# A change to a kernel

A Trainium2 kernel in raw Bass. Each change is traced through the code before it is run; then its result is given, and at the end why.

## The inputs

From the reference program:

~~~python
kernel_name = 'mk_decoder_preln_d2_seqx_r8_8f3ab1'
~~~

The reference program's inputs, by name, type and shape:

~~~text
x: float32 [32, 128, 128]
ctx_1024: float32 [32, 77, 128]
L0_attn_W_attn: float32 [128, 384]
L0_attn_b_attn: float32 [384]
L0_attn_W_proj: float32 [128, 128]
L0_attn_b_proj: float32 [128]
L0_xattn_ln1_w: float32 [128]
L0_xattn_ln1_b: float32 [128]
L0_xattn_ln2_w: float32 [128]
L0_xattn_ln2_b: float32 [128]
L0_xattn_Wq: float32 [128, 1024]
L0_xattn_Wkv: float32 [128, 2048]
L0_xattn_Wo: float32 [1024, 128]
L0_ffn_w_gate: float32 [384, 128]
L0_ffn_w_up: float32 [384, 128]
L0_ffn_w_down: float32 [128, 384]
L1_attn_w_qkv: float32 [384, 128]
L1_attn_w_out: float32 [128, 128]
L1_attn_b_out: float32 [128]
L1_xattn_Wq: float32 [128, 128]
L1_xattn_bq: float32 [128]
L1_xattn_Wkv: float32 [128, 256]
L1_xattn_bkv: float32 [256]
L1_xattn_Wproj: float32 [128, 128]
L1_xattn_bproj: float32 [128]
L1_ffn_gate_w: float32 [64, 128]
L1_ffn_gate_bias: float32 [64]
L1_ffn_eg_w: float32 [64, 64, 128]
L1_ffn_eu_w: float32 [64, 64, 128]
L1_ffn_ed_w: float32 [64, 128, 64]
L1_ffn_sg_w: float32 [128, 128]
L1_ffn_su_w: float32 [128, 128]
L1_ffn_sd_w: float32 [128, 128]
~~~

## The kernel

This version passes the check below. Parts that the changes do not touch are left out, as marked.

~~~python
from contextlib import ExitStack
import concourse.bass as bass
import numpy as np
from concourse import mybir
F32 = mybir.dt.float32
BF16 = mybir.dt.bfloat16
F32R = mybir.dt.float32r
I16 = mybir.dt.int16
U16 = mybir.dt.uint16
ALU = mybir.AluOpType
ACT = mybir.ActivationFunctionType
AX = mybir.AxisListType
B, T, C, L = 32, 128, 128, 77
H, D = 16, 8
HC, NC = 4, 4
# ... lines 16 to 21 left out
def wait(engine, semaphore, value):
    if isinstance(semaphore, Count):
        semaphore, value = semaphore.semaphore, value + semaphore.before
    if not isinstance(value, int) or value > 0:
        engine.wait_ge(semaphore, value)
# ... lines 27 to 36 left out
class Attention:
    def __init__(self, keys, cross, paired, first_value, split_weights, measures_context, causal, mask, wq, wk, wv, wo, bq, bk, bv, base):
        self.keys, self.cross, self.first_value, self.split_weights = keys, cross, first_value, split_weights
        self.paired, self.ahead = paired, 8 if paired else 6
# ... lines 41 to 45 left out
        self.q_rows = self.k_rows = self.ones = None
        self.s = self.earlier = self.later = None
    def queries(self, b, c):
# ... lines 49 to 57 left out
    def maxima(self, b):
        if self.paired:
            return self.q_pack[DATA:128, b // 2 % RING, :, b % 2, :]
        return self.q_pack[DATA:128, b % SLOTS, :, :]
    def wait_loaded(self, engine, b):
        if self.paired:
            wait(engine, self.s.loaded[b // 2 % SLOTS], 80 * (b // 2 // SLOTS) + 80)
        else:
            wait(engine, self.s.loaded[b % SLOTS], 80 * (b // SLOTS) + 80)
class Count:
    def __init__(self, semaphore, before):
        self.semaphore, self.before = semaphore, before
class AttentionSemaphores:
# ... lines 71 to 74 left out
    def __init__(self, sem, stage):
# ... lines 76 to 82 left out
        self.queries = count("queries", B)
        self.keys = count("keys", B)
        self.query_lows = count("query_lows", B)
        self.key_lows = count("key_lows", B)
        self.packed = count("packed", 48 * B)
        self.loaded = [Count(sem[f"loaded{k}"], (0, 20 * B, 30 * B)[stage]) for k in range(SLOTS)]
        self.valued = count("valued", B)
        self.values = count("values", B)
        self.widened = count("widened", B)
        self.scores = count("scores", NC * B)
        self.maxed = count("maxed", NC * B)
        self.max_t = count("max_t", B)
        self.max_s = count("max_s", B)
        self.scores_t = count("scores_t", NC * B)
# ... lines 97 to 106 left out
        self.updated = count("updated", B)
        self.measured = count("measured", B)
# ... lines 109 to 114 stand in the diff
DATA = HC * FED
SUM = D
def place(a, b):
    if not isinstance(b, int) or 0 <= b < B:
        return a, b
    if b >= B and a.later is not None:
# ... lines 121 to 124 left out
def over_sequences(body):
    for b in range(B):
        body(b, b % SLOTS)
# ... lines 128 to 131 left out
def attention_tensor(pe, nc, m, a, tail=None, in_gap=None):
    def transpose_inputs(a, q, v, maxima_before):
        s = a.s
        wait(pe, s.normed, q + 2)
        wait(pe, s.values, q)
        wait(pe, s.max_s, maxima_before)
        for k in range(2):
            last = nc.tensor.transpose(m.front[:, 128 * k:128 * k + 128], m.xn[:, k, :], m.ident[:])
        if a.cross:
            wait(pe, s.keys, q)
# ... lines 142 to 145 left out
    def ask(a, q):
        wait(pe, a.s.inputs_t, q + 2)
        wait(pe, a.s.keys, q)
        nc.tensor.matmul(m.asked[:, 0:256], a.wq, m.xt[:], start=True, stop=True)
    def key(a, q):
        n = 2 * a.columns
        nc.tensor.matmul(m.asked[:, 256:256 + n], a.wk, m.ct[:, 0:n] if a.cross else m.xt[:], start=True, stop=True)\
            .then_inc(a.s.keyed.semaphore, 2)
    def value(a, q, maxima_before):
        wait(pe, a.s.values, q)
        wait(pe, a.s.max_s, maxima_before)
# ... lines 157 to 165 left out
    def scores(a, b, u, c):
# ... lines 167 to 173 left out
        nc.tensor.matmul(bank.rearrange("p (h k) -> p h k", h=HC), a.queries(b, c)[0:DATA], a.keys_of_heads(b, c)[0:DATA],
                         start=a.mask is None, stop=True)\
            .then_inc(s.scores.semaphore, 1)
    def transpose_maxima(a, b, values_before):
        wait(pe, a.s.maxed, NC * b + NC)
        wait(pe, a.s.values, values_before)
        nc.tensor.matmul(m.front[DATA:128, 0:128], m.nmx[:, b % 2].rearrange("p h k c -> p (h k c)").bitcast(F32), m.ident[:],
                         start=True, stop=True)\
            .then_inc(a.s.max_t.semaphore, 1)
    def scores_t(a, b, u, c):
        s, j = a.s, NC * b + c
        if c == 0:
            wait(pe, s.max_s, b + 1)
        wait(pe, s.exped, j - 1)
        bank = m.flip[c % 2]
        for h in range(HC):
            last = nc.tensor.matmul(bank[0:a.keys, 128 * h:128 * h + 128], a.keys_of_head(b, c, h),
                                    a.queries(b, c), start=True, stop=True)
        last.then_inc(s.scores_t.semaphore, 1)
# ... lines 193 to 203 left out
    def transpose_sums(a, b):
        wait(pe, a.s.sums_s, b + 1)
        wait(pe, a.s.updated, b)
# ... lines 207 to 215 left out
    def body(b, u):
        before, front = place(a, b - 1), place(a, b - u % 2 + a.ahead)
        maxima_before = b + 2 - (B if front and front[0] is not a else 0)
        for c in range(NC):
# ... lines 220 to 247 left out
            if c == 3 and place(a, b + 2):
                owner, n = place(a, b + 2)
                done = b - u % 2 + a.ahead + 2 * (u % 2)
                transpose_maxima(owner, n, min(done, B) if isinstance(b, int) and a.later is None else done if owner is a else done - B)
            if tail is not None and isinstance(b, int):
                tail(b, c)
    def front(q, v, maxima_before):
        transpose_inputs(a, q, v, maxima_before)
# ... lines 256 to 261 stand in the diff
        front(2, 1, 0)
        pe.wait_ge(m.s.masks, m.masks_in)
        for c in range(NC):
            scores(a, 0, 0, c)
        transpose_maxima(a, 0, 4)
        front(4, 0, 1)
# ... lines 268 to 273 left out
        pe.wait_ge(m.s.sloped, 16 * SLOTS + 16)
# ... lines 275 to 284 left out
def attention_scalar(act, nc, m, a, rest_roots=None, tail=None, in_gap=None):
    def copy_inputs(a, q):
        wait(act, a.s.transposed, q + 2)
        wait(act, a.s.valued, q)
        if a.cross:
            nc.scalar.copy(m.ct[:, 0:2 * a.columns].rearrange("p (k t) -> p k t", k=2),
                           m.asked[:, 0:256].rearrange("p (k t) -> p k t", k=2)[:, :, 0:a.columns])
        nc.scalar.copy(m.xt[:], m.front[:, 0:256]).then_inc(a.s.inputs_t.semaphore, 2)
    def query(a, q, high):
        if high:
            nc.scalar.activation(m.q_hi[:], m.asked[:, 0:256], ACT.Identity, bias=a.bq, scale=float(D) ** -0.5)\
                .then_inc(a.s.queries.semaphore, 2)
        else:
            wait(act, a.s.keyed, q + 2)
            wait(act, a.s.packed, 48 * q)
            nc.scalar.activation(m.q_lo[:], m.asked[:, 0:256], ACT.Identity, bias=a.bq, scale=float(D) ** -0.5)
    def key(a, q, high):
        n = 2 * a.columns
        if high:
            nc.scalar.activation(m.k_hi[:, 0:n], m.asked[:, 256:256 + n], ACT.Identity, bias=a.bk, scale=1.0)\
                .then_inc(a.s.keys.semaphore, 2)
        else:
            nc.scalar.activation(m.k_lo[:, 0:n], m.asked[:, 256:256 + n], ACT.Identity, bias=a.bk, scale=1.0)
    def copy_maxima(a, b):
        wait(act, a.s.max_t, b + 1)
        nc.scalar.copy(a.maxima(b), m.front[DATA:128, 0:128].unsqueeze(1).broadcast_to([128 - DATA, NC, T]))\
            .then_inc(a.s.max_s.semaphore, 1)
    def exponentials(a, b, c):
        s, j = a.s, NC * b + c
        wait(act, s.scores_t, j + 1)
        wait(act, s.weighted, j - NC + 1)
        nc.scalar.activation(m.pt[0:a.keys, c, :, :].rearrange("p h t -> p (h t)"), m.flip[c % 2][0:a.keys, :],
                             ACT.Exp).then_inc(s.exped.semaphore, 1)
# ... lines 318 to 326 left out
    def body(b, u):
        before, front = place(a, b - 1), place(a, b - u % 2 + a.ahead)
        for c in range(NC):
            exponentials(a, b, c)
# ... lines 331 to 339 stand in the diff
                copy_inputs(*front)
            if c == 0 and u % 2 == 1 and front:
                query(*front, high=False)
            if c == 1 and u % 2 == 1 and front:
                query(*front, high=True)
                key(*front, high=False)
            if c == 2 and u % 2 == 1 and front:
                key(*front, high=True)
            if c == 3 and before:
# ... lines 349 to 361 stand in the diff
                copy_maxima(a, q // 2 - 1)
    over_sequences(body)
    if a.later is None:
        copy_sums(a, B - 1)
        if in_gap is not None:
# ... lines 367 to 370 left out
def attention_vector(dve, nc, m, a, link, rest_statistics=None, rest_norms=None, tail=None, in_gap=None):
    def normalise(a, q):
        wait(dve, a.s.transposed, q)
        for k in range(2):
            last = nc.vector.tensor_scalar(m.xn[:, k, :], tok(m.x, q + k), one(m.rstd, q + k), one(m.shift, q + k),
                                           ALU.mult, ALU.add)
        last.then_inc(a.s.normed.semaphore, 2)
    def values(a, q):
        wait(dve, a.s.valued, q + 2)
        if a.first_value:
            dst = m.v0[:, q:q + 2] if isinstance(q, int) else m.v0[:, bass.ds(q, 2)]
            nc.vector.tensor_copy(dst, m.front[:, 128:130])
        nc.vector.tensor_copy(two(a.v_store, q)[0:a.keys], m.front[0:a.keys, 256:512]).then_inc(a.s.values.semaphore, 2)
    def maxima(a, b, c):
        s, j = a.s, NC * b + c
        wait(dve, s.scores, j + 1)
        if c == 0:
            wait(dve, s.max_t, b - 1)
        nc.vector.tensor_reduce(m.nmx[:, b % 2, :, 0, c],
                                m.score[c % 2][:, 0:HC * a.columns].rearrange("p (h k) -> p h k", h=HC)[:, :, 0:a.keys],
                                AX.X, ALU.max, negate=True).then_inc(s.maxed.semaphore, 1)
    def heads_out(a, b):
# ... lines 393 to 398 left out
        nc.vector.tensor_tensor(m.o[:].rearrange("p (h d) -> p h d", d=D), sums[:, :, 0:D],
                                m.rs[:].unsqueeze(2).broadcast_to([128, H, D]), ALU.mult).then_inc(s.heads_out.semaphore, 1)
    def update(a, b):
        wait(dve, a.s.projected_out, b + 1)
        wait(dve, a.s.based, b + 1)
        nc.vector.tensor_tensor(tok(m.x, b), m.back[:, 128:256], tok(m.x, b), ALU.add)\
            .then_inc(a.s.updated.semaphore, 1)
    def statistics(a, b):
        wait(dve, a.s.updated, b + 1)
        nc.vector.bn_stats(m.stats[:, b, :] if isinstance(b, int) else
                           m.stats[:, bass.ds(b, 1), :].rearrange("p a k -> p (a k)"), tok(m.x, b))\
            .then_inc(a.s.measured.semaphore, 1)
    def context_statistics(b):
        dve.wait_ge(m.s.ctx_in, 16 * SLOTS)
        nc.vector.bn_stats(m.cstats[0:L, b, :] if isinstance(b, int) else
                           m.cstats[0:L, bass.ds(b, 1), :].rearrange("p a k -> p (a k)"),
                           tok(m.ctx, b)[0:L]).then_inc(m.s.stats, 1)
    def body(b, u):
        for c in range(NC):
# ... lines 418 to 420 left out
            if c == 1 and a.measures_context and exists(b - SLOTS):
                context_statistics(b - SLOTS)
            if c == 3 and a.measures_context and isinstance(b, int) and b >= B - SLOTS:
                context_statistics(b)
            if c == 1 and a.later is not None and isinstance(b, int) and b == B - a.ahead - 4:
# ... lines 426 to 437 stand in the diff
                normalise(*place(a, b + a.ahead + 2))
            if c == 1 and u % 2 == 1 and place(a, b - 1 + a.ahead):
                values(*place(a, b - 1 + a.ahead))
            if c < NC - 1 and place(a, b + 2):
                maxima(*place(a, b + 2), c + 1)
            elif c == NC - 1 and place(a, b + 3):
# ... lines 444 to 449 stand in the diff
        normalise(a, 2)
        if rest_statistics is not None:
            rest_statistics()
        values(a, 0)
        normalise(a, 4)
        if rest_norms is not None:
# ... lines 456 to 468 left out
    if a.later is None:
# ... lines 470 to 476 left out
        wait(dve, a.s.measured, B)
def attention_pool(pool, nc, m, a, fill_later=None, tail=None):
# ... lines 479 to 483 left out
    def query_lows(a, q):
        wait(pool, a.s.queries, q + 2)
        nc.gpsimd.tensor_tensor(m.q_lo[:], m.q_lo[:], m.q_hi[:].bitcast(F32), ALU.subtract)\
            .then_inc(a.s.query_lows.semaphore, 2)
    def key_lows(a, q):
        wait(pool, a.s.keys, q + 2)
        n = 2 * a.columns
        nc.gpsimd.tensor_tensor(m.k_lo[:, 0:n], m.k_lo[:, 0:n], m.k_hi[:, 0:n].bitcast(F32), ALU.subtract)\
            .then_inc(a.s.key_lows.semaphore, 2)
    def widen_values(a, b, u):
        wait(pool, a.s.values, b + 1)
        wait(pool, a.s.weighted, NC * (b - 1))
        nc.gpsimd.tensor_copy(m.vx[0:a.keys, u % 2, :, 0:D],
                              tok(a.v_store, b)[0:a.keys].rearrange("p (h d) -> p h d", d=D)).then_inc(a.s.widened.semaphore, 1)
# ... lines 498 to 502 left out
    def body(b, u):
# ... lines 504 to 533 left out
def attention_sync(sp, m, a, load_context=None, load_experts=None, load_more=None):
    def save(a, places, v):
        for src, rows, part in places:
            view = src[:] if src in (m.q_lo, m.k_lo) else src[:].bitcast(F32)
            sp.dma_start(rows[v, :, PART * part:PART * part + PART].rearrange("j r c t -> (r c) j t"),
                         view[:, 0:rows.shape[-1]]).then_inc(a.s.packed.semaphore, 16)
    def save_queries(a, q):
        v = q // 2 % 2
        wait(sp, a.s.query_lows, q + 2)
        if a.paired and q >= SLOTS:
            a.wait_loaded(sp, q - SLOTS)
        elif q == SLOTS:
            a.wait_loaded(sp, 0)
            a.wait_loaded(sp, 1)
        save(a, ((m.q_hi, a.q_rows, 0), (m.q_lo, a.q_rows, 1), (m.q_hi, a.q_rows, 2)), v)
    def save_keys(a, q):
        wait(sp, a.s.key_lows, q + 2)
        save(a, ((m.k_hi, a.k_rows, 0), (m.k_hi, a.k_rows, 1), (m.k_lo, a.k_rows, 2)), q // 2 % 2)
    def load_rows(a, b):
        s, u, v = a.s, b % SLOTS, b // 2 % 2
        wait(sp, s.packed, 96 * (b // 2) + 96)
        wait(sp, s.scores_t, NC * (b - SLOTS) + NC)
        at = 128 * (b % 2)
        sp.dma_start(a.q_pack[0:DATA, u, :, :].bitcast(F32),
                     a.q_rows[v].rearrange("j r c t -> (j r) c t")[:, :, at:at + 128]).then_inc(s.loaded[u].semaphore, 16)
        for j in range(HC):
            sp.dma_start(a.k_diag[FED * j:FED * j + FED, u, j, :, :].bitcast(F32),
                         a.k_rows[v, j, :, :, at:at + a.columns]).then_inc(s.loaded[u].semaphore, 16)
    def load_pair(a, p):
        s = a.s
        wait(sp, s.packed, 96 * p + 96)
        wait(sp, s.scores_t, NC * 2 * (p - RING + 1))
        sp.dma_start(a.q_pack[0:DATA, p % RING, :, :, :].rearrange("r c k t -> r (c k t)").bitcast(F32),
                     a.q_rows[p % 2].rearrange("j r c t -> (j r) (c t)")).then_inc(s.loaded[p % SLOTS].semaphore, 16)
        for j in range(HC):
            sp.dma_start(a.k_diag[FED * j:FED * j + FED, p % RING, j, :, :].bitcast(F32), a.k_rows[p % 2, j])\
                .then_inc(s.loaded[p % SLOTS].semaphore, 16)
    def body(b, u):
# ... lines 572 to 581 left out
    def by_sequences(b):
        if place(a, b + SLOTS):
            load_rows(*place(a, b + SLOTS))
        if b % 2 == 1 and place(a, b - 1 + a.ahead):
            save_queries(*place(a, b - 1 + a.ahead))
            save_keys(*place(a, b - 1 + a.ahead))
    def by_pairs(b):
        if b % 2 == 1 and place(a, b + a.ahead + 1) and place(a, b + a.ahead + 1)[0].cross:
            load_context(place(a, b + a.ahead + 1)[1])
        if b % 2 == 0 and place(a, b - 2 + a.ahead):
            save_queries(*place(a, b - 2 + a.ahead))
            save_keys(*place(a, b - 2 + a.ahead))
# ... lines 594 to 612 stand in the diff
    pool.wait_ge(s.raw[u], 16 + 8 * (k - u))
    nc.gpsimd.tensor_copy(m.w_hi[:, :, at], m.raw[:, u, :, :]).then_inc(s.split_hi, 1)
    pool.wait_ge(s.split_hi, k + 1)
    nc.gpsimd.tensor_tensor(m.w_lo[:, :, at], m.raw[:, u, :, :], m.w_hi[:, :, at].bitcast(F32),
                            ALU.subtract).then_inc(s.split, 1)
class WideSemaphores:
    def __init__(self, sem, stage):
# ... lines 620 to 628 left out
        self.queries = sem(f"{stage}_queries")
        self.scores = sem(f"{stage}_scores")
# ... lines 631 to 641 left out
        self.updated = sem(f"{stage}_updated")
        self.scaled = sem(f"{stage}_scaled")
        self.summed = sem(f"{stage}_summed")
        self.measured = sem(f"{stage}_measured")
# ... lines 646 to 658 left out
def wide_tensor(pe, nc, m, s, first):
# ... lines 660 to 671 left out
    def transpose_inputs(p, v, k, asked):
        pe.wait_ge(s.latents, 2 * p + 1)
        pe.wait_ge(s.contexts, 2 * p + 1)
        wait(pe, s.queries, asked)
        for part in range(2):
            last = nc.tensor.transpose(m.ask[:, 128 * part:128 * part + 128], m.kv[:, v, k, part, :], m.ident[:])
        last.then_inc(s.transposed, 1)
    def ask(p, v, c):
        wait(pe, s.queries, XC * p + c)
        if c == 0:
            pe.wait_ge(s.inputs_lo, p + 1)
        for h in range(2):
            last = in_parts(m.ask[:, 256 * h:256 * h + 256].rearrange("p (k t) -> p k t", k=2),
                            m.score_hi[:, 2 * c + h, :], m.score_lo[:, 2 * c + h, :],
                            m.kvt_hi[:, v, :, :], m.kvt_lo[:, v, :, :])
        last.then_inc(s.asked, 1)
    def scores(p, v, n):
        j, c, k = STEPS * p + n, n // 2, n % 2
        pe.wait_ge(s.queries, XC * p + c + 1)
        wait(pe, s.exped, j - 1)
        for h in range(2):
            last = nc.tensor.matmul(m.score[k][:, KP * h:KP * h + KW], m.qs[:, c % 2, h, k, :],
                                    m.kvt[:, v, k, 0:KW], start=True, stop=True)
        last.then_inc(s.scores, 1)
# ... lines 696 to 705 left out
    def weigh(p, v, n):
# ... lines 707 to 712 left out
        for part in range(2):
            keys = slice(256 * part, 256 * part + 256)
# ... lines 715 to 733 left out
    def body(p, v):
# ... lines 735 to 780 left out
    def run():
        pe.wait_ge(s.weight_lows, 8)
        pe.wait_ge(m.s.zeros, 6)
        over_pairs(body)
        weigh(PAIRS - 1, 1, STEPS - 1)
        project_out(PAIRS - 1, 1, XC - 1)
        transpose_output(PAIRS - 1, 0)
    return tail, second_scores, run
def wide_scalar(act, nc, m, s):
    def copy_inputs(p, v, k):
        act.wait_ge(s.transposed, 2 * p + k + 1)
        wait(act, s.scores, STEPS * (p - 1))
        nc.scalar.copy(m.kvt_hi[:, v, k, :], m.ask[:, 0:128])
        nc.scalar.copy(m.kvt[:, v, k, :], m.ask[:, 0:256]).then_inc(s.inputs_t, 1)
# ... lines 795 to 816 left out
    def body(p, v):
# ... lines 818 to 855 left out
    def run():
        over_pairs(body)
        copy_heads(PAIRS - 1, 1, XC - 1)
        copy_output(PAIRS - 1)
    return tail, first_exponentials, run
def wide_vector(dve, nc, m, s, first, link):
# ... lines 862 to 867 left out
    def normalise(p, i):
# ... lines 869 to 878 left out
    def maxima(p, v, n):
        j, k = STEPS * p + n, n % 2
        dve.wait_ge(s.scores, j + 1)
        nc.vector.tensor_reduce(m.nmax[:, k, 0:2],
                                m.score[k][:, 0:2 * KP].rearrange("p (h k) -> p h k", h=2)[:, :, 0:KW],
                                AX.X, ALU.max, negate=True).then_inc(s.maxed, 1)
# ... lines 885 to 935 left out
    def body(p, v):
# ... lines 937 to 992 left out
    def run():
# ... lines 994 to 1007 left out
def wide_pool(pool, nc, m, s, first):
# ... lines 1009 to 1041 left out
    def body(p, v):
# ... lines 1043 to 1059 left out
    def run():
        wait(pool, first.scores_t, NC * B)
        inputs(0, 0, 2)
        inputs(0, 0, 3)
        wait(pool, first.weighted, NC * B)
        nc.gpsimd.memset(m.pw[:, :, :, KW:256], 0.0).then_inc(m.s.zeros, 1)
        probabilities(0, 0, 0)
        probabilities(0, 0, 1)
        over_pairs(body)
    return tail, run
FI, FT = 384, 3
GB = 4
G = B // GB
QW, QN = GB * T, G
QMAX, WQMAX, QBLOCK = 32767.0, 7.0, 32
MAGIC = 1.5 * 2.0 ** 23
class FeedForwardSemaphores:
    def __init__(self, sem, stage):
        self.local_max = sem(f"{stage}_local_max")
        self.all_max = sem(f"{stage}_all_max")
        self.scaled = sem(f"{stage}_scaled")
# ... lines 1081 to 1097 left out
        self.updated = sem(f"{stage}_updated")
        self.measured = sem(f"{stage}_measured")
(SX, IX, SU, FU, SG, FG, S2, F2, SO, FO) = range(10)
QUANTISE_STEPS = 16
def quantise_weights(dve, nc, m, n):
    w, at, count = (m.wug, 0, 2 * FT * C // QBLOCK) if n < 8 else (m.wdn, 24, FI // QBLOCK)
    flat, blocks = w[:], w[:].rearrange("p (n k) -> p n k", k=QBLOCK)
# ... lines 1105 to 1123 left out
    else:
        last = nc.vector.tensor_tensor(blocks, blocks, s.unsqueeze(2).broadcast_to(wide), ALU.mult)
    last.then_inc(m.s.quantised, 1)
# ... lines 1127 to 1133 stand in the diff
            .then_inc(s.local_max, 1)
        dve.wait_ge(s.all_max, n + 1)
# ... lines 1136 to 1154 left out
    def group_max(g, t):
        dve.wait_ge(s.copied, 2 * FT * g + FT * (t + 1))
# ... lines 1157 to 1167 left out
    nc.vector.memset(m.tmp[:, 7:8], 0.0).then_inc(s.scaled, 1)
    scale_of(global_max(m.amax[:, 0:G], 2), col(SX), SU)
    nc.vector.tensor_scalar(m.tmp[:, 5:6], col(SG), 1.0 / 65536.0, None, ALU.mult).then_inc(s.scaled, 1)
# ... lines 1171 to 1189 left out
    nc.vector.tensor_scalar(m.tmp[:, 4:5], col(S2), col(SU), None, ALU.mult).then_inc(s.scaled, 1)
# ... lines 1191 to 1201 left out
    dve.wait_ge(s.scaled, 3)
    scale_of(global_max(m.amax[:, 3 * G:4 * G], 4), m.tmp[:, 4:5], SO)
    nc.vector.memset(m.tmp[:, 7:8], 0.0).then_inc(s.scaled, 1)
    def round_hidden(n):
        dve.wait_ge(s.sums, G + n + 1)
        wait(dve, s.hidden_out, n - 1)
        nc.vector.tensor_scalar(m.sig[:, n % 2, :], block(m.gate, n), MAGIC, None, ALU.subtract).then_inc(s.hidden, 1)
    def update(n):
        dve.wait_ge(s.hidden_out, n + 1)
        x = block_x(m, n)
        nc.vector.scalar_tensor_tensor(x, m.bank[n % 4][:], col(SO), x, ALU.mult, ALU.add).then_inc(s.updated, 1)
    def statistics(n):
        dve.wait_ge(s.updated, n + 1)
        for b in range(GB * n, GB * n + GB):
            nc.vector.bn_stats(m.stats[:, b, :], tok(m.x, b)).then_inc(s.measured, 1)
    round_hidden(0)
    for n in range(G):
        if n + 1 < G:
# ... lines 1220 to 1228 stand in the diff
    col = lambda k: m.scal[:, k:k + 1]
    def copy_inputs(g):
        act.wait_ge(s.transposed, g + 1)
        wait(act, s.projected, 2 * FT * (g - 1))
        nc.scalar.activation(m.rqt[:, g % 2, :], m.bank[6][:], ACT.Identity, bias=m.magic[:, 1:2]).then_inc(s.rounded_t, 1)
    def copies(g):
        for t in range(2 * FT):
            act.wait_ge(s.projected, 2 * FT * g + t + 1)
            at = g * BW + t % FT * QW
            nc.scalar.copy((m.up if t < FT else m.gate)[:, at:at + QW], m.bank[t][:]).then_inc(s.copied, 1)
# ... lines 1239 to 1243 left out
    def sigmoid(n):
        act.wait_ge(s.gates, n + 1)
        wait(act, s.rounded_sigmoids, n - 1)
        nc.scalar.activation(m.sig[:, n % 2, :], m.g16[:, n % 3, :], ACT.Sigmoid, scale=col(SG)).then_inc(s.sigmoids, 1)
    def round_up(n):
        nc.scalar.activation(block(m.up16, n), block(m.up, n), ACT.Identity, scale=col(FU)).then_inc(s.ups, 1)
    def rounding_sum(n, k):
        nc.scalar.activation(block(m.gate, n), block(m.gate, n), ACT.Identity, bias=m.magic[:, 0:1], scale=col(k))\
            .then_inc(s.sums, 1)
# ... lines 1253 to 1259 left out
    act.wait_ge(s.scaled, 1)
    round_gate(0)
    for n in range(G):
# ... lines 1263 to 1265 left out
        if n == 1:
            act.wait_ge(s.scaled, 2)
        if n % 2 == 1:
            round_up(n // 2)
    act.wait_ge(s.scaled, 3)
    diagonals = m.k_diag1[:].rearrange("p u h c t -> p (u h c) t")
    def fill(n):
        return nc.scalar.copy(diagonals[:, RING * n:RING * n + RING, :],
                              m.blocks[:, RING * n:RING * n + RING].unsqueeze(2).broadcast_to([128, RING, 2 * T]))
    act.wait_ge(s.ups, G // 2)
    for n in range(G):
        rounding_sum(n, F2)
# ... lines 1278 to 1290 stand in the diff
                            m.wug[:, t * 128:t * 128 + 128], m.ident[:])
    for t in range(FT):
# ... lines 1293 to 1295 left out
    def transpose_inputs(g):
        pe.wait_ge(s.input_sums, g + 1)
        wait(pe, s.rounded_t, g)
        for q in range(GB):
            last = nc.tensor.transpose(m.bank[6][:, q * 128:q * 128 + 128], m.rq[:, g % 2, q * 128:q * 128 + 128],
                                       m.ident[:])
        last.then_inc(s.transposed, 1)
    def group(g):
        pe.wait_ge(s.rounded_t, g + 1)
        for t in range(2 * FT):
            wait(pe, s.copied, 2 * FT * (g - 1) + t + 1)
# ... lines 1307 to 1314 left out
    pe.wait_ge(s.copied, 2 * FT * G)
    def down(n):
        pe.wait_ge(s.hidden, n + 1)
        wait(pe, s.updated, n - 3)
        for q in range(GB):
            for t in range(FT):
                last = nc.tensor.matmul(m.bank[n % 4][:, q * 128:q * 128 + 128],
                                        m.sig[:, n % 2, t * QW + q * 128:t * QW + q * 128 + 128],
                                        m.wdn_t[:, t * 128:t * 128 + 128], start=t == 0, stop=t == FT - 1)
# ... lines 1324 to 1329 stand in the diff
        nc.gpsimd.partition_all_reduce(m.gmax[:, n:n + 1], m.lmax[:, n:n + 1], 128,
                                       bass.bass_isa.ReduceOp.max).then_inc(s.all_max, 1)
# ... lines 1332 to 1335 left out
class ExpertSemaphores:
    def __init__(self, sem, stage):
# ... lines 1338 to 1343 left out
        self.scores = sem(f"{stage}_scores")
# ... lines 1345 to 1358 left out
        self.updated = sem(f"{stage}_updated")
def moe_tensor(pe, nc, m, s):
    def transpose_inputs(g):
        pe.wait_ge(s.normed, g + 1)
        for q in range(GB):
            last = nc.tensor.transpose(m.misc[:, q * 128:q * 128 + 128], m.xg[:, q, :], m.ident[:])
        last.then_inc(s.x_t, 1)
# ... lines 1366 to 1405 left out
    def body(g, u):
        before, after = group_exists(g - 1), group_exists(g + 1)
# ... lines 1408 to 1439 left out
def moe_scalar(act, nc, m, s):
    def copy_inputs(g):
        act.wait_ge(s.x_t, g + 1)
        wait(act, s.x_lo, g)
        nc.scalar.copy(m.xf[:], m.misc[:]).then_inc(s.x_f, 1)
# ... lines 1445 to 1465 left out
    def body(g, u):
        before, after = group_exists(g - 1), group_exists(g + 1)
# ... lines 1468 to 1489 left out
def moe_vector(dve, nc, m, s):
    def normalise(g):
        wait(dve, s.x_t, g)
        for q in range(GB):
            b = GB * g + q
            last = nc.vector.tensor_scalar(m.xg[:, q, :], tok(m.x, b), one(m.rstd, b), one(m.shift, b),
                                           ALU.mult, ALU.add)
        last.then_inc(s.normed, 1)
# ... lines 1498 to 1504 left out
        at = ROUTE_STEPS * g + n
# ... lines 1506 to 1585 left out
    def body(g, u):
        before, after = group_exists(g - 1), group_exists(g + 1)
# ... lines 1588 to 1608 left out
def moe_pool(pool, nc, m, s):
# ... lines 1610 to 1619 left out
    def body(g, u):
# ... lines 1621 to 1630 left out
def moe_sync(sp, m, s, out, x_view):
# ... lines 1632 to 1648 left out
    def body(g, u):
# ... lines 1650 to 1663 left out
def inverse_root(nc, m, s, link, n, value, out, p, at=slice(0, B)):
# ... lines 1665 to 1672 left out
def variances(nc, m, s, link, stats, p=128, at=slice(0, B)):
    st, t0, t1, var = stats[0:p, at], m.t0[0:p, at], m.t1[0:p, at], m.var[0:p, at]
    link(nc.vector.tensor_tensor(t0, st[:, :, 1], st[:, :, 4], ALU.subtract))
    link(nc.vector.tensor_tensor(t0, t0, t0, ALU.mult))
    link(nc.vector.tensor_tensor(t1, st[:, :, 2], st[:, :, 5], ALU.add))
    link(nc.vector.tensor_scalar(t1, t1, 1.0 / C, None, ALU.mult))
    link(nc.vector.scalar_tensor_tensor(var, t0, 0.25, t1, ALU.mult, ALU.add))
    nc.vector.tensor_scalar(m.vare[0:p, at], var, EPS, None, ALU.add).then_inc(s.to_root, 1)
def norms(nc, m, s, link, n, stats, rstd, shift, p=128, at=slice(0, B)):
    st, t0 = stats[0:p, at], m.t0[0:p, at]
    inverse_root(nc, m, s, link, n, m.vare[0:p, at], rstd[0:p, at], p, at)
    link(nc.vector.tensor_tensor(t0, st[:, :, 1], st[:, :, 4], ALU.add))
    link(nc.vector.scalar_tensor_tensor(shift[0:p, at], t0, -0.5, rstd[0:p, at], ALU.mult, ALU.mult))
def norm_vector(nc, m, s, link, n, stats, rstd, shift, p=128):
    variances(nc, m, s, link, stats, p)
    norms(nc, m, s, link, n, stats, rstd, shift, p)
def renorm_begin(nc, m, s, link, at):
    t0, rstd = m.t0[:, at], m.rstd[:, at]
# ... lines 1691 to 1735 left out
def root_scalar(act, nc, m, s, n, p=128, at=slice(0, B)):
    act.wait_ge(s.to_root, n)
    nc.scalar.activation(m.root[0:p, at], m.vare[0:p, at], ACT.Sqrt).then_inc(s.rooted, 1)
def program(nc, io, out):
    arena = ExitStack()
    with arena:
# ... lines 1742 to 1752 left out
        m.stats = sb("stats", [128, B, 6])
        m.cstats = sb("cstats", [128, B, 6])
        m.rstd = sb("rstd", [128, B])
        m.shift = sb("shift", [128, B])
# ... lines 1757 to 1760 left out
        m.root = sb("root", [128, B])
# ... lines 1762 to 1769 left out
        m.c.root = sb("c_root", [128, B])
# ... lines 1771 to 1793 left out
        m.blocks = sb("blocks", [128, RING * H])
# ... lines 1795 to 1861 left out
        m.sp = sb("sp", [128, GB * E])
        m.sq = sb("sq", [128, GB * E])
        with ExitStack() as part:
# ... lines 1865 to 1873 left out
            m.kvt_lo = over("kvt_lo", [128, 2, 2, T], F32R)
            m.qs = over("qs", [128, 2, 2, 2, T])
# ... lines 1876 to 1887 stand in the diff
            m.xf = over("xf", [128, 512])
            m.x_hi = over("x_hi", [128, 2, 512], F32R)
# ... lines 1890 to 1911 left out
        m.q_hi = sb("q_hi", [128, 2 * T], F32R)
        m.q_lo = sb("q_lo", [128, 2 * T])
        m.k_hi = sb("k_hi", [128, 2 * T], F32R)
        m.k_lo = sb("k_lo", [128, 2 * T])
        m.xt = sb("xt", [128, 2 * T])
        m.ct = sb("ct", [128, 2 * T])
        m.vx = sb("vx", [128, 2, H, ROWS])
        m.pt = sb("pt", [128, NC, HC, T])
        m.nmx = sb("nmx", [128, 2, HC, 2, NC], F32R)
# ... lines 1921 to 1933 left out
        m.score, m.flip, m.front = bank[0:2], bank[2:4], bank[6]
        m.mix, m.ask, m.out, m.products = bank[4:6], bank[6], bank[7], bank[7]
# ... lines 1936 to 1941 left out
        m.s.scaled = sem("all_scaled")
# ... lines 1943 to 1946 left out
        m.s.wide_in = sem("all_wide_in")
        m.s.ctx_in = sem("all_ctx_in")
        m.s.stats = sem("all_stats")
# ... lines 1950 to 1953 left out
        m.s.zeros = sem("all_zeros")
        m.s.route = sem("all_route")
        m.s.stored = sem("all_stored")
        m.es.split_hi, m.es.split = sem("experts_split_hi"), sem("experts_split")
        m.es.raw = [sem("experts_raw0"), sem("experts_raw1")]
# ... lines 1959 to 1964 stand in the diff
            keys=T, cross=False, paired=False, first_value=False, split_weights=False, measures_context=True,
            causal=True, mask=lambda c: m.alibi[:, 512 * c:512 * c + 512],
            wq=m.w0[:, 0:128], wk=m.w0[:, 128:256], wv=m.w0[:, 256:384], wo=m.w0o[:],
            bq=col(0), bk=col(1), bv=col(2), base=m.bases[:, 0, :])
        attn1 = Attention(
            keys=T, cross=False, paired=True, first_value=True, split_weights=False, measures_context=False,
# ... lines 1971 to 1973 left out
        cross = Attention(
            keys=L, cross=True, paired=True, first_value=False, split_weights=True, measures_context=False, causal=False, mask=None,
            wq=m.w4q[:], wk=m.w4kv[:, 0:128], wv=m.w4kv[:, 128:256], wo=m.w4o[:],
            bq=col(3), bk=col(4), bv=col(5), base=m.bases[:, 2, :])
        attn0.s, attn1.s, cross.s = s0, s3, s4
        attn1.later, cross.earlier = cross, attn1
        stages = (attn0, m.k_diag0, m.q_pack0, m.v_store0), (attn1, m.k_diag1, m.q_pack1, m.v_store1), \
                 (cross, m.k_diag2, m.q_pack2, m.v_store2)
        for n, (a, a.k_diag, a.q_pack, a.v_store) in enumerate(stages):
            a.q_rows, a.k_rows = (nc.dram_tensor(f"{side}_rows{n}", (2, HC, FED, NC, 2 * columns), F32, kind="Internal").ap()
# ... lines 1984 to 2011 left out
        with nc.Block() as block:
# ... lines 2013 to 2063 left out
            def _(pool):
# ... lines 2065 to 2073 left out
                def clear_values(before):
                    nc.gpsimd.memset(m.vx[:], 0.0).then_inc(m.s.zeros, 1)
                    pool.wait_ge(m.s.zeros, before + 1)
                    nc.gpsimd.memset(m.vx[:, :, :, SUM:SUM + 1], 1.0).then_inc(m.s.zeros, 1)
# ... lines 2078 to 2083 left out
                for part in m.s.loaded:
                    pool.wait_ge(part, 16)
                tail, run_wide = wide_pool(pool, nc, m, s1, s0)
                attention_pool(pool, nc, m, attn0, tail=tail)
# ... lines 2088 to 2094 stand in the diff
                wait(pool, s3.scores_t, NC * B)
                attention_pool(pool, nc, m, cross)
                split_experts(pool, nc, m, m.es, B, 0)
                moe_pool(pool, nc, m, s5)
            @block.scalar
            def _(act):
# ... lines 2101 to 2103 left out
                for u in range(2):
                    last = nc.scalar.copy(m.k_diag0[:, u, :, :, :].rearrange("p h c t -> p (h c) t"),
                                          m.blocks[:, 0:H].unsqueeze(2).broadcast_to([128, H, T]))
                last.then_inc(m.s.filled, 1)
                root_scalar(act, nc, m, m.s, 1, at=slice(0, per))
                act.wait_ge(m.s.scaled, 1)
                tail, first_exponentials, run_wide = wide_scalar(act, nc, m, s1)
                attention_scalar(act, nc, m, attn0, lambda: root_scalar(act, nc, m, m.s, 2, at=slice(per, B)),
                                 tail, first_exponentials)
# ... lines 2113 to 2122 stand in the diff
                link = Chain(dve, m.s.chain)
                def first_statistics(b):
                    nc.vector.bn_stats(m.stats[:, b, :], tok(m.x, b)).then_inc(m.s.stats, 1)
                def rest_statistics():
# ... lines 2127 to 2130 left out
                    dve.wait_ge(m.s.stats, B)
# ... lines 2132 to 2137 left out
                dve.wait_ge(m.s.stats, per)
# ... lines 2139 to 2145 left out
                link(nc.vector.tensor_scalar(m.cols[:, 3:4], m.cols[:, 3:4], float(D) ** -0.5, None, ALU.mult))
                nc.vector.memset(m.tmp[:, 7:8], 0.0).then_inc(m.s.scaled, 1)
                tail, first_maxima, run_wide = wide_vector(dve, nc, m, s1, s0, link)
# ... lines 2149 to 2159 stand in the diff
                pe.wait_ge(m.s.zeros, 4)
                tail, second_scores, run_wide = wide_tensor(pe, nc, m, s1, s0)
# ... lines 2162 to 2169 stand in the diff
def constants():
    eye = np.eye(128, dtype=np.float32)
    at = np.arange(T)
    rel = (at[None, :] - at[:, None]).astype(np.float32)
    slope = 2.0 ** -np.arange(1, H + 1, dtype=np.float32)
# ... lines 2175 to 2179 left out
    blocks = np.zeros((128, RING, HC, NC), np.float32)
# ... lines 2181 to 2233 left out
~~~

## The check

Each version is built for the chip and then run in the instruction-level simulator with its race detector on. The run must end, and the outputs must be finite and agree with the reference within bounds. A version can fail by a data race, a semaphore race, a deadlock, NaN or inf, wrong values, a read of memory that it has not written, or a refusal by the build. The simulator fills memory that was never written with NaN and refuses most reads of bytes that still belong to an earlier tile. The race detector takes semaphore waits and drains, with what follows from them, as order. Queue order serves between TensorE's matmuls and transposes, except in the row-tile case below; on another engine it does not order a compute instruction's write after an earlier compute instruction's read, whatever the distance. It also counts as data races, when nothing orders them, two engines on one PSUM bank and 32-partition quadrant, reads included; two matmuls from different row tiles of one tiling mode into one bank and quadrant; and two Pool instructions in which different Q7 cores both read or both write the same 16 partitions, the cores being counted from each operand's start partition. A wait on an engine's compute instruction covers its earlier compute instructions. Most reads of SBUF or PSUM bytes last written under another tensor's name are refused, padding included.

## Change 1, to the kernel above

~~~diff
--- before.py
+++ after.py
@@ -109,6 +109,7 @@
 SLOTS = 4
 RING = 3
 FIRST, SECOND = slice(0, B // 2), slice(B // 2, B)
+EARLY, REST = slice(0, 8), slice(8, B)
 PARTS, PART = 3, 8
 ROWS = 32
 FED = PARTS * PART
@@ -256,6 +257,26 @@
         ask(a, q)
         key(a, q)
         value(a, q, maxima_before)
+    def opening(n):
+        if n in (3, 5):
+            transpose_inputs(a, n - 3, (n - 3) // 2, 0)
+        if n in (4, 6):
+            ask(a, n - 4)
+            key(a, n - 4)
+            value(a, n - 4, 0)
+    def run():
+        front(4, 0, 0)
+        for b in range(2):
+            for c in range(NC):
+                scores(a, b, b, c)
+            wait(pe, a.s.max_s, b)
+            transpose_maxima(a, b, 6)
+        front(6, 1, 2)
+        scores(a, 2, 2, 0)
+        scores_t(a, 0, 0, 0)
+        over_sequences(body)
+    if a.earlier is None and a.paired:
+        return opening, run
     if a.earlier is None:
         pe.wait_ge(m.s.weights, m.weights_in)
         front(0, 0, 0)
@@ -331,9 +352,9 @@
             if c == 0 and place(a, b + 1) and not (b == 0 and a.earlier is None):
                 copy_maxima(*place(a, b + 1))
             if c == 1 and a.later is not None and isinstance(b, int) and b == B - a.ahead - 4:
-                root_scalar(act, nc, m, m.s, 11, at=FIRST)
+                root_scalar(act, nc, m, m.s, 12, at=FIRST)
             if c == 2 and a.earlier is not None and isinstance(b, int) and b == 1:
-                root_scalar(act, nc, m, m.s, 12, at=SECOND)
+                root_scalar(act, nc, m, m.s, 13, at=SECOND)
             if c == 0 and before:
                 copy_sums(*before)
             if c == 1 and u % 2 == 0 and front:
@@ -349,13 +370,31 @@
                 copy_heads(*before)
             if tail is not None and isinstance(b, int):
                 tail(b, c)
-    if a.earlier is None:
+    def front(q):
+        for high in (False, True):
+            query(a, q, high)
+        for high in (False, True):
+            key(a, q, high)
+    def opening():
+        root_scalar(act, nc, m, m.s, 10, at=EARLY)
+        copy_inputs(a, 0)
+        front(0)
+        copy_inputs(a, 2)
+        front(2)
+        copy_inputs(a, 4)
+        root_scalar(act, nc, m, m.s, 11, at=REST)
+        nc.scalar.activation(m.c.root[:, 0:H], m.blocks[:, 0:H], ACT.Exp)
+        front(4)
+        copy_maxima(a, 0)
+        copy_maxima(a, 1)
+        copy_inputs(a, 6)
+        front(6)
+    if a.earlier is None and a.paired:
+        opening()
+    elif a.earlier is None:
         for q in range(0, a.ahead, 2):
             copy_inputs(a, q)
-            for high in (False, True):
-                query(a, q, high)
-            for high in (False, True):
-                key(a, q, high)
+            front(q)
             if q == 0 and rest_roots is not None:
                 rest_roots()
             if q in (2, 4):
@@ -426,12 +465,12 @@
                 wait(dve, a.s.measured, B // 2)
                 variances(nc, m, m.s, link, m.stats, at=FIRST)
             if c == 3 and a.later is not None and isinstance(b, int) and b == B - a.ahead - 4:
-                norms(nc, m, m.s, link, 11, m.stats, m.rstd, m.shift, at=FIRST)
+                norms(nc, m, m.s, link, 12, m.stats, m.rstd, m.shift, at=FIRST)
             if c == 1 and a.earlier is not None and isinstance(b, int) and b == 1:
                 wait(dve, a.earlier.s.measured, B)
                 variances(nc, m, m.s, link, m.stats, at=SECOND)
             if c == 1 and a.earlier is not None and isinstance(b, int) and b == 2:
-                norms(nc, m, m.s, link, 12, m.stats, m.rstd, m.shift, at=SECOND)
+                norms(nc, m, m.s, link, 13, m.stats, m.rstd, m.shift, at=SECOND)
             if c == 2 and place(a, b - 1):
                 heads_out(*place(a, b - 1))
             if c == 3 and u % 2 == 0 and place(a, b + a.ahead + 2):
@@ -444,6 +483,33 @@
                 maxima(*place(a, b + 3), 0)
             if tail is not None and isinstance(b, int):
                 tail(b, c)
+    def opening(n):
+        if n == 2:
+            dve.wait_ge(m.fs.measured, 8)
+            variances(nc, m, m.s, link, m.stats, at=EARLY)
+        if n == 3:
+            nc.vector.memset(m.nmx[:, :, :, 1, :].bitcast(F32), 1.0)
+            norms(nc, m, m.s, link, 10, m.stats, m.rstd, m.shift, at=EARLY)
+            normalise(a, 0)
+        if n in (5, 7):
+            values(a, n - 5)
+            normalise(a, n - 3)
+    def run():
+        dve.wait_ge(m.fs.measured, B)
+        variances(nc, m, m.s, link, m.stats, at=REST)
+        values(a, 4)
+        normalise(a, 6)
+        for c in range(NC):
+            maxima(a, 0, c)
+        norms(nc, m, m.s, link, 11, m.stats, m.rstd, m.shift, at=REST)
+        for c in range(NC):
+            maxima(a, 1, c)
+        values(a, 6)
+        normalise(a, 8)
+        maxima(a, 2, 0)
+        over_sequences(body)
+    if a.earlier is None and a.paired:
+        return opening, run
     if a.earlier is None:
         nc.vector.memset(m.nmx[:, :, :, 1, :].bitcast(F32), 1.0)
         normalise(a, 0)
@@ -594,19 +660,31 @@
         if b % 2 == 1 and place(a, b + 2 * RING - 1):
             owner, n = place(a, b + 2 * RING - 1)
             load_pair(owner, n // 2)
-    if a.earlier is None:
+    def save_highs_first(q):
+        v = q // 2 % 2
+        wait(sp, a.s.queries, q + 2)
+        save(a, ((m.q_hi, a.q_rows, 0), (m.q_hi, a.q_rows, 2)), v)
+        wait(sp, a.s.keys, q + 2)
+        save(a, ((m.k_hi, a.k_rows, 0), (m.k_hi, a.k_rows, 1)), v)
+        wait(sp, a.s.query_lows, q + 2)
+        save(a, ((m.q_lo, a.q_rows, 1),), v)
+        wait(sp, a.s.key_lows, q + 2)
+        save(a, ((m.k_lo, a.k_rows, 2),), v)
+    if a.earlier is None and a.paired:
+        for p in range(2):
+            save_highs_first(2 * p)
+            load_pair(a, p)
+        save_queries(a, SLOTS)
+        save_keys(a, SLOTS)
+        load_pair(a, 2)
+    elif a.earlier is None:
         for p in range(2):
             save_queries(a, 2 * p)
             save_keys(a, 2 * p)
-            if a.paired:
-                load_pair(a, p)
-            else:
-                load_rows(a, 2 * p)
-                load_rows(a, 2 * p + 1)
+            load_rows(a, 2 * p)
+            load_rows(a, 2 * p + 1)
         save_queries(a, SLOTS)
         save_keys(a, SLOTS)
-        if a.paired:
-            load_pair(a, 2)
     over_sequences(body)
 def split_experts(pool, nc, m, s, k, u):
     at = slice(k * 128, k * 128 + 128) if isinstance(k, int) else bass.ds(k * 128, 128)
@@ -1127,7 +1205,7 @@
 BW = FT * QW
 def block(t, n):
     return t[:, n * BW:(n + 1) * BW]
-def ffn_vector(dve, nc, m, s, link):
+def ffn_vector(dve, nc, m, s, link, opening):
     col = lambda k: m.scal[:, k:k + 1]
     def global_max(parts, n):
         nc.vector.tensor_reduce(m.lmax[:, n:n + 1], parts, AX.X, ALU.max, apply_absolute_value=True)\
@@ -1220,9 +1298,9 @@
             round_hidden(n + 1)
         if n > 0:
             statistics(n - 1)
+        opening(n)
         update(n)
     statistics(G - 1)
-    dve.wait_ge(s.measured, B)
 def block_x(m, n):
     return m.x[:, n * GB * C:(n + 1) * GB * C]
 def ffn_scalar(act, nc, m, s):
@@ -1278,13 +1356,15 @@
         if n < G // 2:
             round_up(G // 2 + n)
         fill(n)
-    act.wait_ge(s.scaled, 4)
     act.wait_ge(s.ups, G)
     for n in range(G):
-        rounding_sum(n, FO)
         last = fill(G + n)
     last.then_inc(m.s.zeros, 1)
-def ffn_tensor(pe, nc, m, s):
+    nc.scalar.activation(m.c.root[:, 0:H], m.blocks[:, 0:H], ACT.Sqrt)
+    act.wait_ge(s.scaled, 4)
+    for n in range(G):
+        rounding_sum(n, FO)
+def ffn_tensor(pe, nc, m, s, opening):
     pe.wait_ge(m.s.quantised, QUANTISE_STEPS)
     for t in range(2 * FT):
         nc.tensor.transpose(m.bank[t // 4][:, (t % 4) * 128:(t % 4) * 128 + 128],
@@ -1324,6 +1404,7 @@
         last.then_inc(s.hidden_out, 1)
     for n in range(G):
         down(n)
+        opening(n)
 def ffn_pool(pool, nc, m, s):
     for n in range(5):
         pool.wait_ge(s.local_max, n + 1)
@@ -1876,12 +1957,12 @@
             m.ew = over("ew", [128, 2, 2, KW])
         with ExitStack() as part:
             over = placer(part)
-            m.sig = over("sig", [128, 2, FT * QW])
             m.rq = over("rq", [128, 2, 512])
             m.rqt = over("rqt", [128, 2, 512])
+            m.up16 = over("up16", [128, FT * B * T], I16)
+            m.sig = over("sig", [128, 2, FT * QW])
             m.wug_t = over("wug_t", [128, 2 * FT * C])
             m.wdn_t = over("wdn_t", [128, FI])
-            m.up16 = over("up16", [128, FT * B * T], I16)
         with ExitStack() as part:
             over = placer(part)
             m.xg = over("xg", [128, GB, C])
@@ -1959,6 +2040,7 @@
         shared = {n: sem(f"attention_{n}") for n in AttentionSemaphores.NAMES}
         s0, s3, s4 = (AttentionSemaphores(shared, n) for n in range(3))
         s1, s2, s5 = WideSemaphores(sem, "wide"), FeedForwardSemaphores(sem, "ffn"), ExpertSemaphores(sem, "moe")
+        m.fs = s2
         s4.copied = [sem("cross_copied0"), sem("cross_copied1")]
         col = lambda k: m.cols[:, k:k + 1]
         attn0 = Attention(
@@ -2088,7 +2170,6 @@
                 run_wide()
                 pool.wait_ge(m.s.wide_in, m.wide_loads)
                 ffn_pool(pool, nc, m, s2)
-                pool.wait_ge(s2.updated, G)
                 clear_values(7)
                 pool.wait_ge(m.s.zeros, 9)
                 attention_pool(pool, nc, m, attn1, fill_later)
@@ -2113,10 +2194,9 @@
                 run_wide()
                 root_scalar(act, nc, m, m.s, 9)
                 ffn_scalar(act, nc, m, s2)
-                root_scalar(act, nc, m, m.s, 10)
                 attention_scalar(act, nc, m, attn1)
                 attention_scalar(act, nc, m, cross)
-                root_scalar(act, nc, m, m.s, 13)
+                root_scalar(act, nc, m, m.s, 14)
                 moe_scalar(act, nc, m, s5)
             @block.vector
             def _(dve):
@@ -2149,11 +2229,11 @@
                 attention_vector(dve, nc, m, attn0, link, rest_statistics, rest_norms, tail, first_maxima)
                 run_wide()
                 norm_vector(nc, m, m.s, link, 9, m.stats, m.rstd, m.shift)
-                ffn_vector(dve, nc, m, s2, link)
-                norm_vector(nc, m, m.s, link, 10, m.stats, m.rstd, m.shift)
-                attention_vector(dve, nc, m, attn1, link)
+                opening, run_attention = attention_vector(dve, nc, m, attn1, link)
+                ffn_vector(dve, nc, m, s2, link, opening)
+                run_attention()
                 attention_vector(dve, nc, m, cross, link)
-                norm_vector(nc, m, m.s, link, 13, m.stats, m.rstd, m.shift)
+                norm_vector(nc, m, m.s, link, 14, m.stats, m.rstd, m.shift)
                 moe_vector(dve, nc, m, s5)
             @block.tensor
             def _(pe):
@@ -2162,8 +2242,9 @@
                 attention_tensor(pe, nc, m, attn0, tail, second_scores)
                 run_wide()
                 pe.wait_ge(m.s.wide_in, m.wide_loads)
-                ffn_tensor(pe, nc, m, s2)
-                attention_tensor(pe, nc, m, attn1)
+                opening, run_attention = attention_tensor(pe, nc, m, attn1)
+                ffn_tensor(pe, nc, m, s2, opening)
+                run_attention()
                 attention_tensor(pe, nc, m, cross)
                 pe.wait_ge(m.es.split, B + 1)
                 moe_tensor(pe, nc, m, s5)
~~~

### Trace

1. The diff, in order.
- `EARLY` = 0:8 and `REST` = 8:32 are new column ranges.
- Tensor gains `opening(n)` and `run()` for attn1, touching bank 6 (`m.front`), `m.asked`, scores in banks 0 and 1, and flip in banks 2 and 3.
- Scalar renumbers roots 11/12 to 12/13 and gains `front(q)` and `opening()`, with roots 10 and 11 and an `Exp` into `m.c.root`.
- Vector is renumbered likewise and gains `opening(n)` and `run()`, touching `stats`, `rstd`, `shift`, `xn`, `nmx` and `v_store`.
- Sync gains `save_highs_first`, on `packed` and the row stores.
- `ffn_vector` calls `opening(n)` before `update(n)` and drops its last measured wait.
- `ffn_scalar` fills earlier, writes a `Sqrt` dummy, and waits `scaled` 4 later.
- `ffn_tensor` calls `opening(n)` after `down(n)`.
- The overlay order becomes rq, rqt, up16, sig, wug_t, wdn_t.
- `m.fs` is new, Pool loses `wait_ge(s2.updated, G)`, and the callers are reordered.

2. Can the engines block each other? G = 8.
- DVE n=2: `statistics(0)` and `statistics(1)` give measured 8, so `wait_ge(m.fs.measured, 8)` is met. `variances` raises `to_root` to 10.
- DVE n=3: `round_hidden(4)` needs hidden_out 3, from `down(2)`. `norms` needs rooted 10. ACT reaches root 10 after its `FO` sums, which print no wait on DVE beyond `scaled` 4. `normalise(a, 0)` gives normed 2.
- PE after `down(3)`: transposes q=0 on normed 2. After `down(4)`: `ask` waits inputs_t 2, then `value` gives valued 2.
- DVE n=5: `round_hidden(6)` needs hidden_out 5, from `down(4)`. `values(a,0)` needs valued 2 and `normalise(a,2)` needs transposed 2. Both come from PE work before `down(5)`.
- PE n=5: transposes q=2 on values 2 and normed 4. PE n=6: `ask` needs keys 2, from ACT `front(0)`.
- DVE n=7: values 4 and normed 6. `down(7)` needs hidden 8, issued at DVE n=6, and updated 4. No cycle appears here.

3. Does `run()` close? PE `front(4,0,0)` needs normed 6, values 4, inputs_t 6 and keys 4. Keys 4 needs ACT `front(2)`, whose low query waits packed 96. Sync's first save makes 2+2+1+1 = 6 DMAs, or 96. ACT `front(4)` waits packed 192, the second save. DVE `values(a,4)` gives values 6, which both `transpose_maxima(a, b, 6)` need. At b=1 PE waits max_s 1, and ACT issues `copy_maxima(a,0)` after `front(4)`. DVE norms 11 waits rooted 11. ACT issues root 11 after `copy_inputs(a,4)`, before any maxima copy, and its `to_root` 11 is at the top of DVE `run`. `front(6,1,2)` needs max_s 2, from the second copy. `maxima(a,2,0)` waits max_t 1. ACT `front(6)` waits packed 288, from the save of q=4, which waits on pair 0 loaded.

4. PSUM: could scores hit a bank that DVE is still updating from? `update(4)` and `update(5)` read banks 0 and 1, while `down(7)` only waited updated 4. The first scores come after `front(4)`, whose normed 6 is incremented in DVE `opening(7)`, behind `update(6)`. A wait on an engine's compute instruction covers its earlier compute instructions, so banks 0, 1 and 2 are free. Bank 3 belongs to `update(7)`. The first flip write there is `scores_t` c=1 in `body`, after `front(6)` waited normed 8, issued after `update(7)`. Ordered.

5. Bank 6 while FFN continues: FFN used it for transposes, and `group` waits `rounded_t` for all of them. `down` writes only banks 0 to 3. Within attention, ACT's copy finishes before `value` through `ask`'s inputs_t wait. The next transposes wait `values`. The Trainium skill's bank-by-quadrant rule is kept on these lines. The definition of `m.asked` is left out.

6. Normalisation data: EARLY covers sequences 0 to 7. `normalise(a,6)` reads 6 and 7, and `normalise(a,8)` comes after norms REST. x blocks 0 and 1 are complete at measured 8. Slices of vare, t0 and root are disjoint. `xn` is rewritten only after `transposed` q. Roots now count 9, 10, 11, 12, 13, 14 on both engines, without a gap.

7. Overlay: rq and rqt take 4096 B each and up16 takes 24576 B, so sig starts 32768 B in. The printed attention tensors are six of 1024 B, vx 4096, pt 8192 and nmx 256, or 18688 B. If they start at the same base they stay below sig and wdn_t, still read by `down`. The neighbours at lines 1890–1911 and 1921–1933 are left out. up16's DVE reads should precede the fifth `local_max`, which Pool waits for and `scaled` 4 follows; the hidden product lines are unseen. Total size of that group is unchanged by reordering.

8. Pool's removed wait. `clear_values(7)` increments zeros, then waits 8. ACT's fill increment is unordered with that memset. If 6 increments precede, 6 + 1 + 1 = 8 needs both, and Pool's next increment follows its own wait, so no other subset can meet it. A waiter on exactly 7 would be ambiguous; none is printed. `fill_later` lies in left-out lines. If it writes over `m.gate` before `round_hidden(7)` it would race, but its place and target are not shown.

9. Early fills: k_diag1's second half now precedes `scaled` 4. The printed `act.wait_ge(s.ups, G)` still stands before it. `v_store1` and `q_pack1` are written before FFN ends; their placement is left out.

10. Dummy writes: `m.c.root[:, 0:H]` is 16 of 32 columns and `m.blocks` has 48. The Exp write follows the Sqrt one through root 10: `to_root` 10 comes after DVE waited for `sums` incremented later than Sqrt. Operands are legal SBUF fp32.

11. Sync rows: q=0 uses v=0 and q=2 uses v=1, so nothing earlier is overwritten. q=4 reuses v=0 and `wait_loaded(sp, 0)` guards it. Each high save follows its `queries` or `keys` wait. ACT rewrites q_hi and k_hi only after packed 96·k. Each `load_pair` waits the full multiple, so partial counts decide nothing.

12. PE's skipped waits for attn1 (`m.s.weights`, `m.s.masks`, `m.s.sloped`) were already met by PE itself in attn0 with the same thresholds. The early returns skip `if a.later is None`, which attn1 would not enter.

13. Weighing: no printed line fails. The riskiest printed access is scores into banks 0 and 1 behind `update(4)` and `update(5)`, closed by `wait(pe, s.normed, q + 2)` with q=4. The remaining risk is a race through unseen overlays or `fill_later`. The forecast is a pass.

Verdict before the run: it passes the check (chance of passing: 70 in 100).

### Result

The version passed the check. It also gave the right result on a Trainium2 chip.

## Why change 1 passed

A near version failed with a data race:

~~~text
RaceCondition: Single-core race (core 0)
WRITE(vx) without proper synchronization with prior op READ(pw) which is PE instruction #6297, but this WRITE is only synchronized with PE instructions through #6284.
Prior Instruction I-27813 :  PE Matmult wait:S[wide_prob_lows]>=253 out=[dt.float32@bank2_set:[[512, 128], [1, 128]]] in=[dt.float32@ident_set:[[128, 128], [1, 128]], dt.float32@pw_set:[[1024, 128], [1, 128]]] start_tensor_calc=True stop_tensor_calc=True is_transpose=True tile_size=(128, 128) tile_position=(0, 0) 
Current Instruction I-3108 :  PL Memset wait:S[all_wide_in]>=240 out=[dt.float32@vx_set:[[1024, 128], [1, 1024]]] mode=Const constant=0  update:S[all_zeros]++1
~~~

From that version to this one:

~~~diff
--- before.py
+++ after.py
@@ -1958,10 +1958,10 @@
         with ExitStack() as part:
             over = placer(part)
-            m.sig = over("sig", [128, 2, FT * QW])
             m.rq = over("rq", [128, 2, 512])
             m.rqt = over("rqt", [128, 2, 512])
+            m.up16 = over("up16", [128, FT * B * T], I16)
+            m.sig = over("sig", [128, 2, FT * QW])
             m.wug_t = over("wug_t", [128, 2 * FT * C])
             m.wdn_t = over("wdn_t", [128, FI])
-            m.up16 = over("up16", [128, FT * B * T], I16)
         with ExitStack() as part:
             over = placer(part)
@@ -2170,6 +2170,6 @@
                 run_wide()
                 pool.wait_ge(m.s.wide_in, m.wide_loads)
-                clear_values(6)
                 ffn_pool(pool, nc, m, s2)
+                clear_values(7)
                 pool.wait_ge(m.s.zeros, 9)
                 attention_pool(pool, nc, m, attn1, fill_later)
~~~

The riskiest access is Pool's `nc.gpsimd.memset(m.vx[:], 0.0)`. In the near version `clear_values(6)` stood before `ffn_pool`, behind `run_wide()` and the wait `all_wide_in` >= 240 (`m.wide_loads`). By the message, that covered PE only through #6284, and the `pw` read is #6297. The message shows that memset racing PE's transpose read of `pw` (I-27813), since `vx` shares bytes with `pw`. The rule, from the check and the message, is that a write needs semaphore order after another engine's earlier read.

Here `clear_values(7)` follows `ffn_pool`, whose `pool.wait_ge(s.local_max, n + 1)` reaches 5. DVE's maxima wait on `s.copied`, ACT's copies on `s.projected`, and PE raises that only after its wide stage. A wait on an engine's compute instruction covers its earlier compute instructions, so the `pw` reads are done.

The kernel before had `pool.wait_ge(s2.updated, G)`, which also covered the `down` matmuls. With it gone, the new overlay order matters: `rq`, `rqt` and `up16` fill 4096 + 4096 + 24576 = 32768 B ahead of `sig` and `wdn_t`, which `down` still reads. That the memset stays below them fits the pass, but base addresses are left out, and the old order with this Pool sequence was not run. The count 7 fits ACT's fill increment coming first or alongside: the wait for 8 needs both.

The trace in hindsight. The forecast was right. Step 7 (overlay) and step 8 (the count of `zeros`) came nearest to the lines that decide it. Neither step asked about the wide stage's `pw` reads under `vx`, the pair in the near message, and the `local_max` chain was used only for `up16`. Steps 7, 8 and 9 rested partly on left-out lines: tensor bases, the `up16` readers, `fill_later`, and the placement of `v_store1` and `q_pack1`. The pass settles these for the check's race detector. Step 5 left the definition of `m.asked` open, settled likewise.

To carry over. When a wait that lets one engine overwrite an overlay is removed or moved, list the readers under every tensor name on those bytes, including those of the stage before, and find the semaphore chain that covers each one.
